# Start-up, first-pair schedule and tail of the paired conditional FFN kernel: weight turning spread between matmuls, loads moved between queues, LoRA terms issued earlier, last store split by column part

A Trainium2 kernel in raw Bass, reviewed for correctness before it was run.

## The reference

~~~python
import numpy as np
import jax
import jax.numpy as jnp
def _softmax(x, axis=-1):
    return jax.nn.softmax(x, axis=axis)
def _gelu(x):
    return jax.nn.gelu(x, approximate=True)
def _silu(x):
    return jax.nn.silu(x)
def _sigmoid(x):
    return jax.nn.sigmoid(x)
def _layernorm(x, axis=-1, eps=1e-05):
    m = jnp.mean(x, axis=axis, keepdims=True)
    v = jnp.var(x, axis=axis, keepdims=True)
    return (x - m) / jnp.sqrt(v + eps)
def _scatter_add(tgt, idx, src, axis=0):
    return tgt.at[idx].add(src)
def _segment_sum(src, seg, n):
    return jax.ops.segment_sum(src, seg, n)
kernel_name = 'mk_adaln_ffn_d1_seqx_r4_cbbf86'
def setup_inputs(seed: int=0):
    np.random.seed(seed)
    _w = jnp.asarray
    def _rec_inputs():
        import jax
        import jax.numpy as jnp
        _rk = jax.random.key(seed)
        x = -7.109e-05 + 0.9999 * jax.random.normal(jax.random.fold_in(_rk, 1), (64, 64, 1024), jnp.float32)
        _lenS = 64 - jax.random.randint(jax.random.fold_in(_rk, 7), (64,), 0, max(1, 64 // 4) + 1, jnp.int32)
        _lenS2 = 64 - jax.random.randint(jax.random.fold_in(_rk, 8), (64,), 0, max(1, 64 // 4) + 1, jnp.int32)
        itok_B_0_15 = jax.random.randint(jax.random.fold_in(_rk, 11), (64,), 0, 16, jnp.int32)
        return (x, itok_B_0_15)
    x, itok_B_0_15 = _rec_inputs()
    def _L0_cond_setup():
        import jax, jax.numpy as jnp
        import numpy as np
        B, C, T = (64, 64, 1024)
        S, D = (16, 64)
        key = jax.random.key(seed)
        k1, k2, k3 = jax.random.split(key, 3)
        x = jax.random.normal(k1, (B, C, T), dtype=jnp.float32)
        condition = jax.random.randint(k2, (B,), 0, S, dtype=jnp.int64)
        bound = float(np.sqrt(6.0 / C))
        weights = jax.random.uniform(k3, (S, C, D), dtype=jnp.float32, minval=-bound, maxval=bound)
        return {'x': x, 'condition': condition, 'weights': weights}
    _L0_cond_all = _L0_cond_setup()
    _L0_cond_in = {k: v for k, v in _L0_cond_all.items() if k in ('weights',)}
    del _L0_cond_all
    def _L0_ffn_setup():
        import jax, jax.numpy as jnp
        import numpy as np
        NUM_EXPERTS = 4
        HIDDEN = 1024
        RANK = 8
        ALPHA = 8.0
        SCALE = ALPHA / RANK
        key = jax.random.key(seed)
        ks = jax.random.split(key, 6)
        B, T, H, E, R = (4, 1024, HIDDEN, NUM_EXPERTS, RANK)
        x = jax.random.normal(ks[0], (B, T, H), dtype=jnp.float32)
        W_up = jax.random.normal(ks[1], (H, H), dtype=jnp.float32) / np.sqrt(H)
        gate_w = jax.random.normal(ks[2], (E, H), dtype=jnp.float32) / np.sqrt(H)
        expert_bias = jnp.zeros((E,), dtype=jnp.float32)
        lora_A = jax.random.normal(ks[3], (E, R, H), dtype=jnp.float32) / np.sqrt(H)
        lora_B = jax.random.normal(ks[4], (E, H, R), dtype=jnp.float32) * 0.01
        return {'x': x, 'W_up': W_up, 'gate_w': gate_w, 'expert_bias': expert_bias, 'lora_A': lora_A, 'lora_B': lora_B}
    _L0_ffn_all = _L0_ffn_setup()
    _L0_ffn_in = {k: v for k, v in _L0_ffn_all.items() if k in ('W_up', 'gate_w', 'expert_bias', 'lora_A', 'lora_B')}
    del _L0_ffn_all
    return {'x': x, 'itok_B_0_15': itok_B_0_15, 'L0_cond_weights': _L0_cond_in['weights'], 'L0_ffn_W_up': _L0_ffn_in['W_up'], 'L0_ffn_gate_w': _L0_ffn_in['gate_w'], 'L0_ffn_expert_bias': _L0_ffn_in['expert_bias'], 'L0_ffn_lora_A': _L0_ffn_in['lora_A'], 'L0_ffn_lora_B': _L0_ffn_in['lora_B']}
def reference(x, itok_B_0_15, L0_cond_weights, L0_ffn_W_up, L0_ffn_gate_w, L0_ffn_expert_bias, L0_ffn_lora_A, L0_ffn_lora_B):
    import jax
    import jax.numpy as jnp
    def _L0_cond_ref(x, condition, weights):
        import jax, jax.numpy as jnp
        import numpy as np
        B, C, T = (64, 64, 1024)
        S, D = (16, 64)
        W = weights[condition]
        return jnp.einsum('bct,bcd->bdt', x, W)
    def _L0_ffn_ref(x, W_up, gate_w, expert_bias, lora_A, lora_B):
        import jax, jax.numpy as jnp
        import numpy as np
        NUM_EXPERTS = 4
        HIDDEN = 1024
        RANK = 8
        ALPHA = 8.0
        SCALE = ALPHA / RANK
        B, T, H = x.shape
        E = gate_w.shape[0]
        x_flat = x.reshape(-1, H)
        logits = x_flat @ gate_w.T + expert_bias
        top1 = jnp.argmax(logits, axis=-1)
        one_hot = jax.nn.one_hot(top1, E, dtype=x_flat.dtype)
        base_out = jnp.einsum('bth,oh->bto', x, W_up)
        z = jnp.einsum('nh,erh->ner', x_flat, lora_A)
        d = jnp.einsum('ner,ehr->neh', z, lora_B) * SCALE
        delta = jnp.einsum('neh,ne->nh', d, one_hot)
        return base_out + delta.reshape(B, T, H)
    x = x + _L0_ffn_ref(_L0_cond_ref(x, itok_B_0_15, L0_cond_weights), L0_ffn_W_up, L0_ffn_gate_w, L0_ffn_expert_bias, L0_ffn_lora_A, L0_ffn_lora_B)
    return x
_drawn_inputs = setup_inputs
def setup_inputs(seed=0):
    import zlib
    import numpy as np
    out = dict(_drawn_inputs(seed))
    spreads = {'L0_ffn_expert_bias': (0.0, 0.1)}
    factors = {}
    for name, (base, spread) in spreads.items():
        noise = np.random.default_rng([zlib.crc32(name.encode()), seed]).standard_normal(out[name].shape)
        drawn = base * np.exp(spread * noise) if base else spread * noise
        out[name] = jnp.asarray(drawn.astype(out[name].dtype))
    for name, factor in factors.items():
        out[name] = (out[name] * factor).astype(out[name].dtype)
    return out
~~~

## The kernel before

This version passed the check below.

~~~python
import concourse.bass as bass
from concourse import mybir
from contextlib import ExitStack
def adaln_ffn_kernel(
    nc: bass.Bass,
    x: bass.AP,
    cond_index: bass.AP,
    cond_weights: bass.AP,
    w_up: bass.AP,
    gate_w: bass.AP,
    expert_bias: bass.AP,
    lora_a: bass.AP,
    lora_b: bass.AP,
    out: bass.AP,
):
    fp32 = mybir.dt.float32
    fp32r = mybir.dt.float32r
    i32 = mybir.dt.int32
    ALU = mybir.AluOpType
    ACT = mybir.ActivationFunctionType
    AX = mybir.AxisListType
    B, C, T = x.shape
    S, _, D = cond_weights.shape
    O, _ = w_up.shape
    E, R, _ = lora_a.shape
    P = 128
    PAIRS = B // 2
    KC = T // P
    OC = O // P
    ER = E * R
    GC = E + ER
    COLS = GC + O
    PARTS = 3
    EDGES = [0, 354, 708, COLS]
    BANK = 512
    UNROLL = 4
    KH = KC // 2
    ROUTE_STEPS = 7
    TURN_BANKS = 3
    TURNS = 1 + 2 * OC + 2
    assert C == D and 2 * D == P and PAIRS % UNROLL == 0 and PAIRS > 2 * UNROLL
    assert all(b - a <= BANK and a % 2 == 0 for a, b in zip(EDGES, EDGES[1:]))
    x_pairs = x.rearrange("(n b) c t -> n (b c) t", b=2)
    out_pairs = out.rearrange("(n b) c t -> n (b c) t", b=2)
    ctx = ExitStack()
    with ctx:
        def sb(name, shape, dt):
            return ctx.enter_context(nc.sbuf_tensor(name, shape, dt))
        def banks(name, n):
            return ctx.enter_context(nc.psum_tensor(name, [P, n, BANK], fp32))
        def sem(name):
            return ctx.enter_context(nc.semaphore(name))
        w_up_sb = sb("w_up_sb", [P, OC, T], fp32)
        cond_sb = sb("cond_sb", [P, S, D], fp32)
        router_sb = sb("router_sb", [GC, T], fp32)
        lora_b_sb = sb("lora_b_sb", [P, E, OC, R], fp32)
        bias_sb = sb("bias_sb", [P, GC], fp32)
        index_sb = sb("index_sb", [1, B], i32)
        wh = sb("wh", [P, KC, COLS], fp32r)
        wl = sb("wl", [P, KC, COLS], fp32r)
        cond_hl = sb("cond_hl", [P, S, 2, D], fp32r)
        lora_b4 = sb("lora_b4", [P, OC, 4, ER], fp32)
        lora_b_hl = sb("lora_b_hl", [P, O], fp32r)
        ident = sb("ident", [P, P], fp32)
        rank_w = sb("rank_w", [P, E], fp32)
        x_sb = sb("x_sb", [P, UNROLL, T], fp32)
        x_hl = sb("x_hl", [P, 2, 2, T], fp32r)
        y_small = sb("y_small", [P, 2, KH * P], fp32)
        y_sum = sb("y_sum", [P, 2, KH * P], fp32)
        yh = sb("yh", [P, 2, KC, P], fp32r)
        yl = sb("yl", [P, 2, KC, P], fp32r)
        out_sb = sb("out_sb", [P, 2, O], fp32)
        scores = sb("scores", [P, GC], fp32)
        best = sb("best", [P, 1], fp32)
        ranks = sb("ranks", [P, E], fp32)
        first = sb("first", [P, 1], fp32)
        z_sel = sb("z_sel", [P, ER], fp32)
        z_parts = sb("z_parts", [P, 4, ER], fp32)
        z_t = sb("z_t", [P, P], fp32r)
        out_ps = [banks(f"out_ps{s}", PARTS) for s in range(2)]
        y_ps = banks("y_ps", 2)
        y_halves = y_ps[:, :, :].rearrange("q n (g a d) -> q (n g) a d", a=2, d=D)
        ident_zero = sem("ident_zero")
        ident_done = sem("ident_done")
        const_done = sem("const_done")
        bias_zero = sem("bias_zero")
        cond_loaded = sem("cond_loaded")
        index_loaded = sem("index_loaded")
        router_loaded = sem("router_loaded")
        bias_loaded = sem("bias_loaded")
        lora_b_loaded = sem("lora_b_loaded")
        w_up_loaded = [sem(f"w_up_loaded{c}") for c in range(OC)]
        x_loaded = [sem(f"x_loaded{s}") for s in range(UNROLL)]
        stored = [sem(f"stored{s}") for s in range(2)]
        cond_high = sem("cond_high")
        cond_low = sem("cond_low")
        lora_b_copied = sem("lora_b_copied")
        turned = sem("turned")
        turned_high = sem("turned_high")
        turned_low = sem("turned_low")
        x_high = sem("x_high")
        x_low = sem("x_low")
        y_done = sem("y_done")
        y_small_out = sem("y_small_out")
        y_summed = sem("y_summed")
        y_high = sem("y_high")
        y_low = sem("y_low")
        scored = sem("scored")
        route_step = sem("route_step")
        z_turned = sem("z_turned")
        z_ready = sem("z_ready")
        part_done = sem("part_done")
        part_out = sem("part_out")
        block = ctx.enter_context(nc.Block())
        def in_groups(eng, work):
            for n in range(UNROLL):
                work(n, n, True, False)
            with eng.Fori(1, PAIRS // UNROLL - 1) as group:
                for n in range(UNROLL):
                    work(group * UNROLL + n, n, False, False)
            for n in range(UNROLL):
                work(PAIRS - UNROLL + n, n, False, True)
        AHEAD = [range(0, 7), range(7, 13), range(13, TURNS)]
        def turn_target(g, w):
            c, half = (g - 1) // 2, (g - 1) % 2
            return w[:, half * KH:(half + 1) * KH, GC + c * P:GC + (c + 1) * P]
        @block.sync
        def _(sp):
            sp.dma_start(x_sb[:, 0, :], x_pairs[0]).then_inc(x_loaded[0], 16)
            for c in range(OC):
                sp.dma_start(w_up_sb[:, c, :], w_up[c * P:(c + 1) * P, :]).then_inc(w_up_loaded[c], 16)
                if c == 2:
                    sp.dma_start(x_sb[:, 1, :], x_pairs[1]).then_inc(x_loaded[1], 16)
            for s in range(2, UNROLL):
                sp.dma_start(x_sb[:, s, :], x_pairs[s]).then_inc(x_loaded[s], 16)
            def turn(p, s, opening, closing):
                sp.wait_ge(part_out, PARTS * p + PARTS)
                sp.dma_start(out_pairs[p], out_sb[:, s % 2, :]).then_inc(stored[s % 2], 16)
                if not closing:
                    sp.dma_start(x_sb[:, s, :], x_pairs[p + UNROLL]).then_inc(x_loaded[s], 16)
            in_groups(sp, turn)
            for s in range(2):
                sp.wait_ge(stored[s], 16 * (PAIRS // 2))
        @block.gpsimd
        def _(pool):
            pool.memset(ident[:, :], 0.0).then_inc(ident_zero, 1)
            pool.memset(bias_sb[:, :], 0.0).then_inc(bias_zero, 1)
            pool.wait_ge(ident_zero, 1)
            pool.affine_select(out=ident[:, :], in_=ident[:, :], compare_op=ALU.not_equal, fill=1.0,
                               base=0, pattern=[[-1, P]], channel_multiplier=1).then_inc(ident_done, 1)
            for e in range(E):
                pool.memset(rank_w[:, e:e + 1], float(E - e)).then_inc(const_done, 1)
        @block.scalar
        def _(act):
            src = cond_weights.rearrange("s c d -> c s d")
            for part in range(2):
                act.dma_start(cond_sb[part * C:(part + 1) * C, :, :], src).then_inc(cond_loaded, 16)
            act.dma_start(index_sb[:, :], cond_index.rearrange("(a n) -> a n", a=1)).then_inc(index_loaded, 16)
            act.dma_start(router_sb[0:E, :], gate_w).then_inc(router_loaded, 16)
            act.dma_start(router_sb[E:GC, :], lora_a.rearrange("e r t -> (e r) t")).then_inc(router_loaded, 16)
            act.wait_ge(bias_zero, 1)
            act.dma_start(bias_sb[:, 0:E], expert_bias.rearrange("(a n) -> a n", a=1).to_broadcast([P, E]))\
               .then_inc(bias_loaded, 16)
            def split_x(p, s, opening):
                act.wait_ge(x_loaded[s], 16 // UNROLL * (p - s) + 16)
                if not opening or p >= 2:
                    act.wait_ge(y_done, 2 * p - 2)
                for b in range(2):
                    rows = slice(b * C, (b + 1) * C)
                    act.activation(x_hl[rows, s % 2, b, :], x_sb[rows, s, :], ACT.Copy).then_inc(x_high, 1)
            def split_y(p, s, half, opening):
                act.wait_ge(y_done, 2 * p + half + 1)
                act.activation(y_small[:, half, :].rearrange("q (g d) -> q g d", d=D), y_halves[:, :, 1, :],
                               ACT.Copy).then_inc(y_small_out, 1)
                if half == 0 and (not opening or p >= 2):
                    act.wait_ge(part_done, PARTS * (p - 1))
                act.wait_ge(y_summed, 2 * p + half + 1)
                act.activation(yh[:, s % 2, half * KH:(half + 1) * KH, :], y_sum[:, half, :], ACT.Copy)\
                   .then_inc(y_high, 1)
            def split_turned(part):
                for g in AHEAD[part]:
                    act.wait_ge(turned, g + 1)
                    src = out_ps[1][:, g % TURN_BANKS, :]
                    if g == 0:
                        dst, src = wh[:, :, 0:GC], src[:, 0:KC * GC]
                    elif g < 1 + 2 * OC:
                        dst = turn_target(g, wh)
                    else:
                        half = g - 1 - 2 * OC
                        dst = lora_b_hl[:, :].rearrange("q (p j) -> q j p", j=OC)[:, half * OC // 2:(half + 1) * OC // 2, :]
                        src = src.rearrange("q (j p) -> q j p", p=P)
                    act.activation(dst, src, ACT.Copy).then_inc(turned_high, 1)
            split_x(0, 0, True)
            act.wait_ge(cond_loaded, 32)
            act.activation(cond_hl[:, :, 0, :], cond_sb[:, :, :], ACT.Copy).then_inc(cond_high, 1)
            act.dma_start(lora_b_sb[:, :, :, :], lora_b.rearrange("e (p j) r -> p e j r", p=P))\
               .then_inc(lora_b_loaded, 16)
            for half in range(2):
                split_y(0, 0, half, True)
            split_turned(0)
            split_x(1, 1, True)
            def turn(p, s, opening, closing):
                begins = opening and s == 0
                if not begins and (not closing or s + 2 < UNROLL):
                    split_x(p + 2, (s + 2) % UNROLL, opening)
                for half in range(2):
                    if not closing or s + 1 < UNROLL:
                        split_y(p + 1, (s + 1) % UNROLL, half, opening)
                    if begins:
                        split_turned(1 + half)
                    if half == 0:
                        act.wait_ge(z_turned, p + 1)
                        if not opening or p >= 1:
                            act.wait_ge(part_done, PARTS * p)
                        act.activation(z_t[:, :], out_ps[s % 2][:, PARTS - 1, 0:P], ACT.Copy).then_inc(z_ready, 1)
                if begins:
                    split_x(p + 2, s + 2, opening)
            in_groups(act, turn)
        @block.tensor
        def _(pe):
            def load_index(p):
                return [pe.value_load(index_sb[0:1, bass.ds(2 * p + b, 1)], min_val=0, max_val=S - 1)
                        for b in range(2)]
            def make_y(p, s, half, opening, index):
                if half == 0:
                    pe.wait_ge(x_low, 2 * p + 2)
                if not opening or p >= 1 or half == 1:
                    pe.wait_ge(y_summed, 2 * p + half)
                for k in range(half * KH, (half + 1) * KH):
                    for b in range(2):
                        at = (k % 2) * 2 * P + b * P
                        mm = pe.matmul(y_ps[:, k % KH // 2, at:at + P], x_hl[:, s % 2, b, k * P:(k + 1) * P],
                                       cond_hl[:, index[b], :, :], start=True, stop=True)
                mm.then_inc(y_done, 1)
            def turn_weights(part):
                for g in AHEAD[part]:
                    if g >= TURN_BANKS:
                        pe.wait_ge(turned_low, g - TURN_BANKS + 1)
                    bank = out_ps[1][:, g % TURN_BANKS, :]
                    if g == 0:
                        pe.wait_ge(router_loaded, 32)
                        for k in range(KC):
                            mm = pe.transpose(bank[:, k * GC:(k + 1) * GC], router_sb[:, k * P:(k + 1) * P],
                                              ident[0:GC, 0:GC])
                    elif g < 1 + 2 * OC:
                        c, half = (g - 1) // 2, (g - 1) % 2
                        pe.wait_ge(w_up_loaded[c], 16)
                        for k in range(KH):
                            t0 = (half * KH + k) * P
                            mm = pe.transpose(bank[:, k * P:(k + 1) * P], w_up_sb[:, c, t0:t0 + P], ident[:, :])
                    else:
                        half = g - 1 - 2 * OC
                        pe.wait_ge(lora_b_copied, 4)
                        for j in range(OC // 2):
                            mm = pe.transpose(bank[:, j * P:(j + 1) * P],
                                              lora_b4[:, half * OC // 2 + j, :, :].rearrange("p n q -> p (n q)"),
                                              ident[:, :])
                    mm.then_inc(turned, 1)
            pe.wait_ge(ident_done, 1)
            pe.wait_ge(index_loaded, 16)
            pe.wait_ge(cond_low, 1)
            index = load_index(0)
            for half in range(2):
                make_y(0, 0, half, True, index)
            turn_weights(0)
            def turn(p, s, opening, closing):
                last = closing and s + 1 == UNROLL
                index = None if last else load_index(p + 1)
                def columns(part):
                    a, b = EDGES[part], EDGES[part + 1]
                    bank = out_ps[s % 2][:, part, 0:b - a]
                    if opening and p == 0:
                        pe.wait_ge(turned_low, AHEAD[part][-1] + 1)
                    elif opening and p == 1 and part == 0:
                        pe.wait_ge(turned_low, TURNS)
                    elif not opening or p >= 2:
                        pe.wait_ge(part_out, PARTS * (p - 2) + part + 1)
                    for k in range(KC):
                        for y, w in ((yh, wh), (yh, wl), (yl, wh)):
                            mm = pe.matmul(bank, y[:, s % 2, k, :], w[:, k, a:b],
                                           start=(k == 0 and y is yh and w is wh), stop=(k == KC - 1 and y is yl))
                    return mm
                pe.wait_ge(y_low, 2 * p + 2)
                columns(0).then_inc(scored, 1)
                if not last:
                    make_y(p + 1, (s + 1) % UNROLL, 0, opening, index)
                if opening and p == 0:
                    turn_weights(1)
                columns(1)
                pe.wait_ge(route_step, ROUTE_STEPS * p + ROUTE_STEPS)
                if not opening or p >= 2:
                    pe.wait_ge(part_out, PARTS * (p - 1))
                pe.transpose(out_ps[s % 2][:, PARTS - 1, 0:P], z_parts[:, :, :].rearrange("p n q -> p (n q)"),
                             ident[:, :]).then_inc(z_turned, 1)
                if not last:
                    make_y(p + 1, (s + 1) % UNROLL, 1, opening, index)
                if opening and p == 0:
                    turn_weights(2)
                pe.wait_ge(z_ready, p + 1)
                columns(2)
                for part in range(PARTS):
                    a, b = max(EDGES[part], GC), EDGES[part + 1]
                    pe.matmul(out_ps[s % 2][:, part, a - EDGES[part]:b - EDGES[part]], z_t[:, :],
                              lora_b_hl[:, a - GC:b - GC], start=False, stop=True,
                              skip_group_check=True).then_inc(part_done, 1)
            in_groups(pe, turn)
        @block.vector
        def _(dve):
            def split_x(p, s):
                for b in range(2):
                    rows, other = slice(b * C, (b + 1) * C), slice((1 - b) * C, (2 - b) * C)
                    dve.wait_ge(x_high, 2 * p + b + 1)
                    dve.tensor_tensor(x_hl[other, s % 2, b, :], x_sb[rows, s, :],
                                      x_hl[rows, s % 2, b, :].bitcast(fp32), ALU.subtract).then_inc(x_low, 1)
            def split_y(p, s, half):
                dve.wait_ge(y_small_out, 2 * p + half + 1)
                dve.tensor_tensor(y_sum[:, half, :].rearrange("q (g d) -> q g d", d=D), y_halves[:, :, 0, :],
                                  y_small[:, half, :].rearrange("q (g d) -> q g d", d=D), ALU.add)\
                   .then_inc(y_summed, 1)
                chunks = slice(half * KH, (half + 1) * KH)
                dve.wait_ge(y_high, 2 * p + half + 1)
                dve.tensor_tensor(yl[:, s % 2, chunks, :], y_sum[:, half, :].rearrange("q (k n) -> q k n", n=P),
                                  yh[:, s % 2, chunks, :].bitcast(fp32), ALU.subtract).then_inc(y_low, 1)
            def split_turned(part):
                for g in AHEAD[part]:
                    dve.wait_ge(turned_high, g + 1)
                    bank = out_ps[1][:, g % TURN_BANKS, :]
                    if g == 0:
                        dve.tensor_tensor(wl[:, :, 0:GC], bank[:, 0:KC * GC].rearrange("p (k c) -> p k c", c=GC),
                                          wh[:, :, 0:GC].bitcast(fp32), ALU.subtract).then_inc(turned_low, 1)
                    elif g < 1 + 2 * OC:
                        dve.tensor_tensor(turn_target(g, wl), bank.rearrange("p (k c) -> p k c", c=P),
                                          turn_target(g, wh).bitcast(fp32), ALU.subtract).then_inc(turned_low, 1)
                    else:
                        half = g - 1 - 2 * OC
                        for n in (1, 3):
                            rows = slice(n * ER, (n + 1) * ER)
                            dst = lora_b_hl[rows, :].rearrange("q (p j) -> q j p", j=OC)[:, half * OC // 2:(half + 1) * OC // 2, :]
                            ins = dve.tensor_tensor(dst, bank[rows, :].rearrange("q (j p) -> q j p", p=P),
                                                    dst.bitcast(fp32), ALU.subtract)
                        ins.then_inc(turned_low, 1)
            def route(p, s):
                def step(n, ins):
                    ins.then_inc(route_step, 1)
                    dve.wait_ge(route_step, ROUTE_STEPS * p + n)
                dve.wait_ge(scored, p + 1)
                step(1, dve.tensor_tensor(scores[:, :], out_ps[s % 2][:, 0, 0:GC], bias_sb[:, :], ALU.add))
                step(2, dve.tensor_reduce(best[:, :], scores[:, 0:E], AX.X, ALU.max))
                step(3, dve.scalar_tensor_tensor(out=ranks[:, :], in0=scores[:, 0:E], scalar=best[:, 0:1],
                                                 in1=rank_w[:, :], op0=ALU.is_equal, op1=ALU.mult))
                step(4, dve.tensor_reduce(first[:, :], ranks[:, :], AX.X, ALU.max))
                step(5, dve.scalar_tensor_tensor(
                    out=z_sel[:, :].rearrange("p (e r) -> p e r", e=E),
                    in0=ranks[:, :].unsqueeze(2).to_broadcast([P, E, R]), scalar=first[:, 0:1],
                    in1=scores[:, E:GC].rearrange("p (e r) -> p e r", e=E), op0=ALU.is_equal, op1=ALU.mult))
                twice = z_sel[:, :].unsqueeze(1).to_broadcast([P, 2, ER])
                step(6, dve.tensor_copy(z_parts[:, 0:2, :].bitcast(fp32r), twice))
                dve.tensor_tensor(z_parts[:, 2:4, :], twice, z_parts[:, 0:2, :], ALU.subtract)\
                   .then_inc(route_step, 1)
            def add_x(p, s, opening):
                if not opening or p >= 2:
                    dve.wait_ge(stored[s % 2], 16 // 2 * (p - s % 2))
                for part in range(PARTS):
                    a, b = max(EDGES[part], GC), EDGES[part + 1]
                    cols = slice(a - GC, b - GC)
                    dve.wait_ge(part_done, PARTS * p + part + 1)
                    dve.tensor_tensor(out_sb[:, s % 2, cols], out_ps[s % 2][:, part, a - EDGES[part]:b - EDGES[part]],
                                      x_sb[:, s, cols], ALU.add).then_inc(part_out, 1)
            split_x(0, 0)
            dve.wait_ge(cond_high, 1)
            dve.tensor_tensor(cond_hl[:, :, 1, :], cond_sb[:, :, :], cond_hl[:, :, 0, :].bitcast(fp32),
                              ALU.subtract).then_inc(cond_low, 1)
            for half in range(2):
                split_y(0, 0, half)
            split_turned(0)
            split_x(1, 1)
            dve.wait_ge(lora_b_loaded, 16)
            for n in range(4):
                dve.tensor_copy(lora_b4[:, :, n, :].rearrange("p j (e r) -> p j e r", e=E),
                                lora_b_sb[:, :, :, :].rearrange("p e j r -> p j e r")).then_inc(lora_b_copied, 1)
            dve.wait_ge(bias_loaded, 16)
            dve.wait_ge(const_done, E)
            def turn(p, s, opening, closing):
                begins = opening and s == 0
                if not begins:
                    add_x(p - 1, (s - 1) % UNROLL, opening)
                    if not closing or s + 2 < UNROLL:
                        split_x(p + 2, (s + 2) % UNROLL)
                route(p, s)
                for half in range(2):
                    if not closing or s + 1 < UNROLL:
                        split_y(p + 1, (s + 1) % UNROLL, half)
                    if begins:
                        split_turned(1 + half)
                if begins:
                    split_x(p + 2, s + 2)
            in_groups(dve, turn)
            add_x(PAIRS - 1, UNROLL - 1, False)
_INS = ['x', 'itok_B_0_15', 'L0_cond_weights', 'L0_ffn_W_up', 'L0_ffn_gate_w', 'L0_ffn_expert_bias',
        'L0_ffn_lora_A', 'L0_ffn_lora_B']
def kernel(**inputs):
    import numpy as _np
    import concourse.bacc as _bacc
    from concourse import mybir as _mybir
    from concourse.bass_utils import run_bass_kernel_spmd as _run
    nc = _bacc.Bacc("TRN2", target_bir_lowering=False, num_devices=1)
    arrays, args = {}, []
    for name in _INS:
        a = _np.ascontiguousarray(inputs[name])
        arrays[f"in_{name}_dram"] = a
        args.append(nc.dram_tensor(f"in_{name}_dram", a.shape, _mybir.dt.from_np(a.dtype), kind="ExternalInput").ap())
    args.append(nc.dram_tensor("out_dram", inputs['x'].shape, _mybir.dt.float32, kind="ExternalOutput").ap())
    adaln_ffn_kernel(nc, *args)
    r = _run(nc, [arrays], core_ids=[0])
    return r.results[0]["out_dram"]
~~~

## The change

The change shortens the start and the end of the kernel. Weight transposes are interleaved with the first pair's two y halves and with its column matmuls, each column part waits only for the weight chunks it reads, and the small loads move from the ACT queue to the SP and Pool queues. The high part of the conditional weights is now made on VectorE. In every pair the LoRA term of parts 0 and 1 is added before the part 2 columns so that VectorE can evacuate earlier, and the last pair is stored part by part.

~~~diff
--- before.py
+++ after.py
@@ -91,8 +91,9 @@
         lora_b_loaded = sem("lora_b_loaded")
         w_up_loaded = [sem(f"w_up_loaded{c}") for c in range(OC)]
         x_loaded = [sem(f"x_loaded{s}") for s in range(UNROLL)]
         stored = [sem(f"stored{s}") for s in range(2)]
+        last_stored = sem("last_stored")
         cond_high = sem("cond_high")
         cond_low = sem("cond_low")
         lora_b_copied = sem("lora_b_copied")
         turned = sem("turned")
@@ -119,29 +120,39 @@
                 for n in range(UNROLL):
                     work(group * UNROLL + n, n, False, False)
             for n in range(UNROLL):
                 work(PAIRS - UNROLL + n, n, False, True)
-        AHEAD = [range(0, 7), range(7, 13), range(13, TURNS)]
+        NEEDED = [1 + 2 * -(-(edge - GC) // P) for edge in EDGES[1:]]
+        EARLY, AHEAD = range(0, 2), range(2, NEEDED[0])
+        WITHIN = [range(NEEDED[0], NEEDED[0] + KC), range(NEEDED[0] + KC, TURNS)]
         def turn_target(g, w):
             c, half = (g - 1) // 2, (g - 1) % 2
             return w[:, half * KH:(half + 1) * KH, GC + c * P:GC + (c + 1) * P]
         @block.sync
         def _(sp):
             sp.dma_start(x_sb[:, 0, :], x_pairs[0]).then_inc(x_loaded[0], 16)
+            sp.dma_start(index_sb[:, :], cond_index.rearrange("(a n) -> a n", a=1)).then_inc(index_loaded, 16)
             for c in range(OC):
                 sp.dma_start(w_up_sb[:, c, :], w_up[c * P:(c + 1) * P, :]).then_inc(w_up_loaded[c], 16)
                 if c == 2:
                     sp.dma_start(x_sb[:, 1, :], x_pairs[1]).then_inc(x_loaded[1], 16)
             for s in range(2, UNROLL):
                 sp.dma_start(x_sb[:, s, :], x_pairs[s]).then_inc(x_loaded[s], 16)
             def turn(p, s, opening, closing):
+                if closing and s + 1 == UNROLL:
+                    for part in range(PARTS):
+                        cols = slice(max(EDGES[part], GC) - GC, EDGES[part + 1] - GC)
+                        sp.wait_ge(part_out, PARTS * p + part + 1)
+                        sp.dma_start(out_pairs[p, :, cols], out_sb[:, s % 2, cols]).then_inc(last_stored, 16)
+                    return
                 sp.wait_ge(part_out, PARTS * p + PARTS)
                 sp.dma_start(out_pairs[p], out_sb[:, s % 2, :]).then_inc(stored[s % 2], 16)
                 if not closing:
                     sp.dma_start(x_sb[:, s, :], x_pairs[p + UNROLL]).then_inc(x_loaded[s], 16)
             in_groups(sp, turn)
-            for s in range(2):
-                sp.wait_ge(stored[s], 16 * (PAIRS // 2))
+            sp.wait_ge(stored[0], 16 * (PAIRS // 2))
+            sp.wait_ge(stored[1], 16 * (PAIRS // 2 - 1))
+            sp.wait_ge(last_stored, 16 * PARTS)
         @block.gpsimd
         def _(pool):
             pool.memset(ident[:, :], 0.0).then_inc(ident_zero, 1)
             pool.memset(bias_sb[:, :], 0.0).then_inc(bias_zero, 1)
@@ -149,19 +160,20 @@
             pool.affine_select(out=ident[:, :], in_=ident[:, :], compare_op=ALU.not_equal, fill=1.0,
                                base=0, pattern=[[-1, P]], channel_multiplier=1).then_inc(ident_done, 1)
             for e in range(E):
                 pool.memset(rank_w[:, e:e + 1], float(E - e)).then_inc(const_done, 1)
+            pool.dma_start(router_sb[0:E, :], gate_w).then_inc(router_loaded, 16)
+            pool.dma_start(router_sb[E:GC, :], lora_a.rearrange("e r t -> (e r) t")).then_inc(router_loaded, 16)
+            pool.wait_ge(bias_zero, 1)
+            pool.dma_start(bias_sb[:, 0:E], expert_bias.rearrange("(a n) -> a n", a=1).to_broadcast([P, E]))\
+                .then_inc(bias_loaded, 16)
+            pool.dma_start(lora_b_sb[:, :, :, :], lora_b.rearrange("e (p j) r -> p e j r", p=P))\
+                .then_inc(lora_b_loaded, 16)
         @block.scalar
         def _(act):
             src = cond_weights.rearrange("s c d -> c s d")
             for part in range(2):
                 act.dma_start(cond_sb[part * C:(part + 1) * C, :, :], src).then_inc(cond_loaded, 16)
-            act.dma_start(index_sb[:, :], cond_index.rearrange("(a n) -> a n", a=1)).then_inc(index_loaded, 16)
-            act.dma_start(router_sb[0:E, :], gate_w).then_inc(router_loaded, 16)
-            act.dma_start(router_sb[E:GC, :], lora_a.rearrange("e r t -> (e r) t")).then_inc(router_loaded, 16)
-            act.wait_ge(bias_zero, 1)
-            act.dma_start(bias_sb[:, 0:E], expert_bias.rearrange("(a n) -> a n", a=1).to_broadcast([P, E]))\
-               .then_inc(bias_loaded, 16)
             def split_x(p, s, opening):
                 act.wait_ge(x_loaded[s], 16 // UNROLL * (p - s) + 16)
                 if not opening or p >= 2:
                     act.wait_ge(y_done, 2 * p - 2)
@@ -176,10 +188,10 @@
                     act.wait_ge(part_done, PARTS * (p - 1))
                 act.wait_ge(y_summed, 2 * p + half + 1)
                 act.activation(yh[:, s % 2, half * KH:(half + 1) * KH, :], y_sum[:, half, :], ACT.Copy)\
                    .then_inc(y_high, 1)
-            def split_turned(part):
-                for g in AHEAD[part]:
+            def split_turned(groups):
+                for g in groups:
                     act.wait_ge(turned, g + 1)
                     src = out_ps[1][:, g % TURN_BANKS, :]
                     if g == 0:
                         dst, src = wh[:, :, 0:GC], src[:, 0:KC * GC]
@@ -190,25 +202,23 @@
                         dst = lora_b_hl[:, :].rearrange("q (p j) -> q j p", j=OC)[:, half * OC // 2:(half + 1) * OC // 2, :]
                         src = src.rearrange("q (j p) -> q j p", p=P)
                     act.activation(dst, src, ACT.Copy).then_inc(turned_high, 1)
             split_x(0, 0, True)
-            act.wait_ge(cond_loaded, 32)
-            act.activation(cond_hl[:, :, 0, :], cond_sb[:, :, :], ACT.Copy).then_inc(cond_high, 1)
-            act.dma_start(lora_b_sb[:, :, :, :], lora_b.rearrange("e (p j) r -> p e j r", p=P))\
-               .then_inc(lora_b_loaded, 16)
-            for half in range(2):
-                split_y(0, 0, half, True)
-            split_turned(0)
+            split_y(0, 0, 0, True)
+            split_turned(EARLY)
+            split_y(0, 0, 1, True)
+            split_turned(AHEAD)
             split_x(1, 1, True)
+            split_turned(WITHIN[0])
             def turn(p, s, opening, closing):
                 begins = opening and s == 0
                 if not begins and (not closing or s + 2 < UNROLL):
                     split_x(p + 2, (s + 2) % UNROLL, opening)
                 for half in range(2):
                     if not closing or s + 1 < UNROLL:
                         split_y(p + 1, (s + 1) % UNROLL, half, opening)
-                    if begins:
-                        split_turned(1 + half)
+                    if begins and half == 0:
+                        split_turned(WITHIN[1])
                     if half == 0:
                         act.wait_ge(z_turned, p + 1)
                         if not opening or p >= 1:
                             act.wait_ge(part_done, PARTS * p)
@@ -231,10 +241,10 @@
                         at = (k % 2) * 2 * P + b * P
                         mm = pe.matmul(y_ps[:, k % KH // 2, at:at + P], x_hl[:, s % 2, b, k * P:(k + 1) * P],
                                        cond_hl[:, index[b], :, :], start=True, stop=True)
                 mm.then_inc(y_done, 1)
-            def turn_weights(part):
-                for g in AHEAD[part]:
+            def turn_weights(groups):
+                for g in groups:
                     if g >= TURN_BANKS:
                         pe.wait_ge(turned_low, g - TURN_BANKS + 1)
                     bank = out_ps[1][:, g % TURN_BANKS, :]
                     if g == 0:
@@ -259,51 +269,53 @@
             pe.wait_ge(ident_done, 1)
             pe.wait_ge(index_loaded, 16)
             pe.wait_ge(cond_low, 1)
             index = load_index(0)
-            for half in range(2):
-                make_y(0, 0, half, True, index)
-            turn_weights(0)
+            make_y(0, 0, 0, True, index)
+            turn_weights(EARLY)
+            make_y(0, 0, 1, True, index)
+            turn_weights(AHEAD)
             def turn(p, s, opening, closing):
                 last = closing and s + 1 == UNROLL
                 index = None if last else load_index(p + 1)
                 def columns(part):
                     a, b = EDGES[part], EDGES[part + 1]
                     bank = out_ps[s % 2][:, part, 0:b - a]
                     if opening and p == 0:
-                        pe.wait_ge(turned_low, AHEAD[part][-1] + 1)
-                    elif opening and p == 1 and part == 0:
-                        pe.wait_ge(turned_low, TURNS)
+                        pe.wait_ge(turned_low, NEEDED[part])
                     elif not opening or p >= 2:
                         pe.wait_ge(part_out, PARTS * (p - 2) + part + 1)
                     for k in range(KC):
                         for y, w in ((yh, wh), (yh, wl), (yl, wh)):
                             mm = pe.matmul(bank, y[:, s % 2, k, :], w[:, k, a:b],
                                            start=(k == 0 and y is yh and w is wh), stop=(k == KC - 1 and y is yl))
+                        if opening and p == 0 and part < len(WITHIN):
+                            turn_weights(WITHIN[part][k:k + 1])
                     return mm
+                def add_delta(part):
+                    a, b = max(EDGES[part], GC), EDGES[part + 1]
+                    pe.matmul(out_ps[s % 2][:, part, a - EDGES[part]:b - EDGES[part]], z_t[:, :],
+                              lora_b_hl[:, a - GC:b - GC], start=False, stop=True,
+                              skip_group_check=True).then_inc(part_done, 1)
                 pe.wait_ge(y_low, 2 * p + 2)
                 columns(0).then_inc(scored, 1)
                 if not last:
                     make_y(p + 1, (s + 1) % UNROLL, 0, opening, index)
-                if opening and p == 0:
-                    turn_weights(1)
                 columns(1)
                 pe.wait_ge(route_step, ROUTE_STEPS * p + ROUTE_STEPS)
                 if not opening or p >= 2:
                     pe.wait_ge(part_out, PARTS * (p - 1))
                 pe.transpose(out_ps[s % 2][:, PARTS - 1, 0:P], z_parts[:, :, :].rearrange("p n q -> p (n q)"),
                              ident[:, :]).then_inc(z_turned, 1)
                 if not last:
                     make_y(p + 1, (s + 1) % UNROLL, 1, opening, index)
+                pe.wait_ge(z_ready, p + 1)
                 if opening and p == 0:
-                    turn_weights(2)
-                pe.wait_ge(z_ready, p + 1)
+                    pe.wait_ge(turned_low, TURNS)
+                add_delta(0)
+                add_delta(1)
                 columns(2)
-                for part in range(PARTS):
-                    a, b = max(EDGES[part], GC), EDGES[part + 1]
-                    pe.matmul(out_ps[s % 2][:, part, a - EDGES[part]:b - EDGES[part]], z_t[:, :],
-                              lora_b_hl[:, a - GC:b - GC], start=False, stop=True,
-                              skip_group_check=True).then_inc(part_done, 1)
+                add_delta(2)
             in_groups(pe, turn)
         @block.vector
         def _(dve):
             def split_x(p, s):
@@ -320,10 +332,10 @@
                 chunks = slice(half * KH, (half + 1) * KH)
                 dve.wait_ge(y_high, 2 * p + half + 1)
                 dve.tensor_tensor(yl[:, s % 2, chunks, :], y_sum[:, half, :].rearrange("q (k n) -> q k n", n=P),
                                   yh[:, s % 2, chunks, :].bitcast(fp32), ALU.subtract).then_inc(y_low, 1)
-            def split_turned(part):
-                for g in AHEAD[part]:
+            def split_turned(groups):
+                for g in groups:
                     dve.wait_ge(turned_high, g + 1)
                     bank = out_ps[1][:, g % TURN_BANKS, :]
                     if g == 0:
                         dve.tensor_tensor(wl[:, :, 0:GC], bank[:, 0:KC * GC].rearrange("p (k c) -> p k c", c=GC),
@@ -365,16 +377,20 @@
                     cols = slice(a - GC, b - GC)
                     dve.wait_ge(part_done, PARTS * p + part + 1)
                     dve.tensor_tensor(out_sb[:, s % 2, cols], out_ps[s % 2][:, part, a - EDGES[part]:b - EDGES[part]],
                                       x_sb[:, s, cols], ALU.add).then_inc(part_out, 1)
-            split_x(0, 0)
+            dve.wait_ge(cond_loaded, 32)
+            dve.tensor_copy(cond_hl[:, :, 0, :], cond_sb[:, :, :]).then_inc(cond_high, 1)
             dve.wait_ge(cond_high, 1)
             dve.tensor_tensor(cond_hl[:, :, 1, :], cond_sb[:, :, :], cond_hl[:, :, 0, :].bitcast(fp32),
                               ALU.subtract).then_inc(cond_low, 1)
-            for half in range(2):
-                split_y(0, 0, half)
-            split_turned(0)
+            split_x(0, 0)
+            split_y(0, 0, 0)
+            split_turned(EARLY)
+            split_y(0, 0, 1)
+            split_turned(AHEAD)
             split_x(1, 1)
+            split_turned(WITHIN[0])
             dve.wait_ge(lora_b_loaded, 16)
             for n in range(4):
                 dve.tensor_copy(lora_b4[:, :, n, :].rearrange("p j (e r) -> p j e r", e=E),
                                 lora_b_sb[:, :, :, :].rearrange("p e j r -> p j e r")).then_inc(lora_b_copied, 1)
@@ -389,10 +405,10 @@
                 route(p, s)
                 for half in range(2):
                     if not closing or s + 1 < UNROLL:
                         split_y(p + 1, (s + 1) % UNROLL, half)
-                    if begins:
-                        split_turned(1 + half)
+                    if begins and half == 0:
+                        split_turned(WITHIN[1])
                 if begins:
                     split_x(p + 2, s + 2)
             in_groups(dve, turn)
             add_x(PAIRS - 1, UNROLL - 1, False)
~~~

## The check

The check is the build for the chip, then a run in the instruction-level simulator with its race detector on. The run must end, and the outputs must be finite and agree with the reference within bounds. The ways it can end:

A. it passes
B. a data race: two accesses to the same memory (SBUF, PSUM or DRAM) that nothing orders, a PSUM bank conflict among them
C. a semaphore race: a wait that different increments can meet, or an increment or clear that is not ordered with a wait and can change what the wait sees
D. deadlock or hang: instructions wait on each other for ever, whether the build finds the cycle, the simulator stops, or the run times out
E. NaN or inf turns up in an output or on the way
F. wrong values: finite, but they differ from the reference by more than the check allows
G. a read of memory that was never written or still holds another tile's data, or an access out of bounds
H. the build refuses the kernel: no space, an operand or instruction that the hardware rules do not allow, or a check of the builder such as low-precision accumulation
I. the chip stops the program with an error

## The review, before the run

Constants: KC=8, KH=4, GC=36, EDGES=[0,354,708,1060]. `NEEDED` is [7,13,17], because the chunk counts ceil(318/128), ceil(672/128) and ceil(1024/128) are 3, 6 and 8. The groups are EARLY 0-1, AHEAD 2-6, WITHIN 7-14 and 15-18, with TURNS=19. PE, ACT and DVE all walk the groups in the same order.

**Least trusted: turning weights inside an open accumulation (pair 0).**
- PSUM: the open group is in `out_ps[0]` and the transposes write `out_ps[1]`. Their start flags clear bits in other banks only.
- Bank reuse: group g waits `turned_low >= g-2`, so DVE has finished group g-3 in the same bank. DVE waits for ACT's `turned_high` before it reads.
- `wh`/`wl`: part 0 reads columns 0:354 while groups 7 and up write from column 36+3·128=420. Part 1 reads 354:708 after `turned_low >= 13`, which covers chunk 5 (676:804). Later writes start at 804. Part 2 waits for 17. The regions are disjoint element by element. The earlier version already had ACT and DVE working on interleaved strided regions of `wh` and `lora_b_hl` concurrently, and it passed.
- `columns(0).then_inc(scored, 1)` attaches to the last column matmul, although group 14's transposes were issued after it. That is the right producer for `route`.

**Deadlock, pair 0.**
- `make_y(0,0,1)` waits `y_summed >= 1`. DVE and ACT produce that in `split_y(0,0,0)`, before EARLY.
- Groups 10-14 inside `columns(0)` need DVE past groups 7-11. Both engines run `split_turned(WITHIN[0])` before their `turn(0)`.
- Group 17 needs `lora_b_copied`, which DVE does before `turn(0)`.
- Group 18 needs `turned_low >= 16`, which DVE reaches after `route(0)` and `split_y(1,1,0)`. These need `scored`, and `y_done >= 3` from the `make_y` that precedes `columns(1)`. There is no cycle.
- ACT copies `z_t` after groups 15-18. PE issues all four before the z transpose.

**Removed p==1 wait.** PE now waits `turned_low` for TURNS in turn 0, before `add_delta(0)`. This covers `lora_b_hl` and all three `out_ps[1]` banks before pair 1 writes them.

**Earlier deltas.**
- `add_delta(0)` writes bank 0 after `route_step >= 7p+7`, so the score read is over.
- The bits from `columns(0)` are still set, because the z transpose touches only bank 2.
- `columns(2)` overwrites bank 2 after `z_ready`.
- `part_done` still rises three per pair in order 0, 1, 2. Waits of `PARTS * p` still mean that the last delta, after `columns(2)`, is done. This protects `z_t` and `yh`.
- DVE reads banks 0 and 1 while PE writes bank 2, so the banks differ. Reuse two pairs later waits on `part_out`.

**Last store.**
- `stored[1]` gets 15 stores (p=1..29). `add_x` at p=31 waits 8·30=240=15·16, and the final wait is also 240.
- `stored[0]` gets 16.
- `last_stored` has three DMAs and one wait, for 48. The column ranges 0:318, 318:672 and 672:1024 cover the row, and each store waits on its own `part_out`.

**Moved loads.**
- `index_sb` keeps its single DMA and PE's wait.
- The bias DMA on Pool follows `pool.wait_ge(bias_zero, 1)`, so the memset is ordered before it.
- Both router DMAs are met by the total, 32.
- `lora_b` needs roughly 512 runs of 256 bytes, with no cast, which is legal on the Pool queue.

**Conditional split.** DVE waits `cond_loaded` for 32, copies into fp32r, waits on its own `cond_high`, then subtracts. PE's `cond_low` covers both writes. DVE already wrote fp32r through `tensor_copy` in `route` and through its subtracts, so rounding and operand rules are familiar. A small numeric doubt remains if rounding differed from ACT's copy.

**Space.** There is no new SBUF or PSUM tensor and only one new semaphore.

A 88%, B 4%, C 1%, D 2%, E 0.5%, F 2%, G 0.5%, H 1.5%, I 0.5%.

Forecast: A

## The result

The version passed the check.

## Which parts matter

Each of these was run through the same check:

- the change without its part at lines 137 to 153 (from `sp.wait_ge(part_out, PARTS * p + PARTS)`) of the kernel before: deadlocked ("DeadlockException: Deadlock detected! / simulate(): machine quiescent with 64 timeline(s) still parked — deadlock: /   core 0 I-194: parked on SemWait { wait: SyncWait { sync_type: semaphore, id: 127, ant_name: Some("turned"), wait_mode: sem_ge_imm, wait_value: Some(1), wait_reg: None }, receive_overhead_ns: 8 }")

## Why

**Moved loads.** This is the one place a run decides. By the hunk header `@@ -149,19`, the removed part reaches from the SP `turn` to just before `@block.scalar`. It therefore holds the Pool DMAs for `router_sb`, `bias_sb` and `lora_b_sb`, as well as the split last store.

The ACT copies of those loads are deleted elsewhere in the change, so without the part no engine issues them. In code order, ACT passes `split_x(0, 0, True)` and `split_y(0, 0, 0, True)`, then meets `act.wait_ge(turned, g + 1)` with g=0. That is a wait for 1, as in the message. PE passes `make_y(0, 0, 0, True, index)`, then meets `pe.wait_ge(router_loaded, 32)` in group 0, ahead of `mm.then_inc(turned, 1)`. So ACT waits for PE, and PE waits for two DMAs that do not exist. The message prints only the wait on `turned`; the PE wait behind it is read from the code.

In the full change the two DMAs give 16 each. `pool.wait_ge(bias_zero, 1)` still stands before the bias DMA.

**Transposes among the column matmuls.** The open accumulation is in `out_ps[0]` and the transposes go to `out_ps[1]`. A start flag therefore clears bits in other banks only. `NEEDED` is 7, 13, 17.
- Part 0 reads columns below 354, while group 7 onwards writes from 420.
- Part 1 reads below 708, while writes not yet finished begin at 804.
- An `AHEAD` one chunk shorter, with its wait shortened alike, would let part 0 read 292:354 unwritten (not run).

**Order of the turning on three engines.** Group 10 comes at k=3 of `columns(0)` and waits for `turned_low` 8, which is VectorE's half of group 7. VectorE runs `split_turned(WITHIN[0])` before `turn(0)`, so it arrives. Had that call come after `route(p, s)`, VectorE would wait for `scored`, which follows the last matmul of `columns(0)`, while PE waited in the middle of it (not run).

In the second batch, group 18 needs `turned_low` 16. VectorE first needs `scored` and then `y_done` 3, and PE issues both before `columns(1)`.

**Earlier LoRA terms.** `pe.wait_ge(z_ready, p + 1)` precedes `add_delta(0)`, so `z_t` is written. PE has by then passed its `route_step` wait, so the score read of bank 0 is over. `columns(2)` starts after the same `z_ready`, so ACT has read the turned z from bank 2. In pair 0, `pe.wait_ge(turned_low, TURNS)` covers `lora_b_hl`. It also covers the three `out_ps[1]` banks before pair 1 writes them.

The third `part_done` of a pair still follows `columns(2)`, so ACT's waits for multiples of `PARTS` still protect `yh` and `z_t`. Issuing all three terms before `columns(2)` would lose part 2's term, because the first matmul of `columns(2)` has `start` set and overwrites bank 2, and the third `part_done` would no longer tell VectorE that part 2 is complete (not run).

**Tail.** `stored[1]` receives 15 stores, 240 in all, which both `add_x` at p=31 and the final wait ask for. The three part stores have their own `last_stored`, waited once at 48. Leaving the old total of 256 on `stored[1]` would hang (not run).

**Conditional split.** The low part subtracts the stored `cond_hl[:, :, 0, :].bitcast(fp32)`. Whatever VectorE's rounding takes off the high part therefore goes into the low part, up to the low part's own rounding to fp32r.

**Not settled.** Only one part was left out, and that run stopped at start-up. The tail, the interleaving and the earlier terms passed the check together. No run separates them, and none shows a gain in time.

## On a chip

The pass does not show how much time the new schedule saves on a chip. The Trainium skill's SBUF page says descriptors for Pool-queue DMAs cannot be written while VectorE runs a two-port copy. The moved loads may therefore be held up by the fp32 copy of `cond_sb` that VectorE makes at start-up; by the semaphores in the code this costs time, not correctness.

## The review in hindsight

The forecast was right. The deciding steps were the walk through the groups on PE, ACT and DVE ("Both engines run `split_turned(WITHIN[0])` before their `turn(0)`") and the column counts for `wh` and `wl`. The line "Both router DMAs are met by the total, 32" touches the dependence that the left-out run exposed. The review did not carry it to group 0, the first PE turn, which waits on that total.

Two arguments were weaker than they needed to be. The precedent given for `wh` was ACT and DVE working side by side. PE reading some columns while ACT and DVE write others is new here, because the earlier version issued no turns within a column part and waited for each batch of turns before the next part. Only the disjoint ranges carry that point.

The doubt "if rounding differed from ACT's copy" could largely be closed from the code, since the subtract reads back the stored high part and `route` already relied on a VectorE copy into fp32r.

## What to carry to other kernels

When loads move from one queue to another, check that each semaphore's full total is still issued somewhere, and follow the first wait that needs it; losing them here parked ACT on a different semaphore, `turned`. When work is interleaved into a chain on one engine, list the order of the same steps on every engine that serves it, and find the first wait that needs another engine's progress.
